# A change to a kernel

A Trainium2 kernel in raw Bass. Each change is traced through the code before it is run; then its result is given, and at the end why.

## The inputs

The reference program's inputs, by name, type and shape:

~~~text
x: float32 [100000, 64]
src: int32 [25000]
dst: int32 [25000]
edge_attr_32: float32 [25000, 32]
L0_gnn_W1: float32 [64, 128]
L0_gnn_b1: float32 [128]
L0_gnn_W2: float32 [128, 64]
L0_gnn_b2: float32 [64]
L1_gnn_W1: float32 [5, 64, 128]
L1_gnn_b1: float32 [5, 128]
L1_gnn_W2: float32 [5, 128, 64]
L1_gnn_b2: float32 [5, 64]
L1_gnn_We1: float32 [5, 32, 64]
L1_gnn_be1: float32 [5, 64]
L1_gnn_We2: float32 [5, 64, 64]
L1_gnn_be2: float32 [5, 64]
L1_gnn_res_w: float32 [5]
L1_gnn_dot_scale: float32 [5]
L1_gnn_ln_g: float32 [5, 64]
L1_gnn_ln_b: float32 [5, 64]
~~~

## The kernel

This version passes the check below. Parts that the changes do not touch are left out, as marked.

~~~python
import concourse.bass as bass
from concourse import mybir
from contextlib import ExitStack, contextmanager
fp32 = mybir.dt.float32
i32 = mybir.dt.int32
ALU = mybir.AluOpType
ACT = mybir.ActivationFunctionType
AX = mybir.AxisListType
N = 100000
E = 25000
F = 64
HID = 128
EF = 32
# ... lines 14 to 18 left out
ET = 8
# ... lines 20 to 22 left out
GRP = BE // 2
# ... lines 24 to 35 left out
W1_C, W2_C, E1_C, E2_C, G_C, B_C, BIAS_C = 0, 128, 192, 320, 448, 512, 576
WC = BIAS_C + 4
CREDIT = 4
class Body:
# ... lines 40 to 46 left out
    def at(self, back, skip=0):
        return self.value(("at", back, skip), (self.layer - skip) * self.count + self.i + 1 + CREDIT - back)
    now = property(lambda self: self.at(0))
    prev = property(lambda self: self.at(1))
# ... lines 51 to 56 left out
    def in2(self, m=1, more=0, skip=0):
        uses = (self.layer - skip) * ((self.count + 1 - self.u) // 2) + self.j * 2 + self.c // 2 + 1
        return self.value(("in2", m, more, skip), uses * (16 * m) + 16 * more)
    def in4(self, m=1, more=0, skip=0):
        uses = (self.layer - skip) * ((self.count + 3 - self.w) // 4) + self.j + self.c // 4 + 1
        return self.value(("in4", m, more, skip), uses * (16 * m) + 16 * more)
def staged(eng, count, *stages, layer=0):
    top = max(ahead for ahead, _ in stages)
    def beside(c, j, lo, hi):
        bodies = {}
        for ahead, step in stages:
            if lo <= c + ahead < hi:
                if ahead not in bodies:
                    bodies[ahead] = Body(eng, c + ahead, j, count, layer)
                step(bodies[ahead])
# ... lines 72 to 90 left out
def norm_moments(nc, dve, t, s, b, G, np_=P):
    st = t["st"][0:np_]
    dve.wait_ge(s["stats"], b.now)
    nc.vector.tensor_tensor(t["tw"][0:np_, 0:G], st[:, 0:G, 1], st[:, 0:G, 4], ALU.add)
    nc.vector.tensor_tensor(t["df"][0:np_, 0:G], st[:, 0:G, 1], st[:, 0:G, 4], ALU.subtract)
    nc.vector.tensor_tensor(t["m2"][0:np_, 0:G], st[:, 0:G, 2], st[:, 0:G, 5], ALU.add).then_inc(s["moms"], 1)
    dve.wait_ge(s["moms"], b.now)
    nc.vector.scalar_tensor_tensor(t["d2"][0:np_, 0:G], t["df"][0:np_, 0:G], 0.25, t["df"][0:np_, 0:G], ALU.mult, ALU.mult).then_inc(s["dsq"], 1)
    dve.wait_ge(s["dsq"], b.now)
    nc.vector.scalar_tensor_tensor(t["var"][0:np_, 0:G], t["m2"][0:np_, 0:G], 1.0 / F, t["d2"][0:np_, 0:G], ALU.mult, ALU.add).then_inc(s["var"], 1)
def norm_rstd(nc, act, t, s, b, G, epsc, np_=P):
    act.wait_ge(s["var"], b.now)
    nc.scalar.activation(t["ln"][0:np_, 0:G], t["var"][0:np_, 0:G], ACT.Ln, bias=epsc[0:np_, 0:1]).then_inc(s["logv"], 1)
    act.wait_ge(s["logv"], b.now)
    nc.scalar.activation(t["rs"][0:np_, 0:G], t["ln"][0:np_, 0:G], ACT.Exp, scale=-0.5).then_inc(s["rstd"], 1)
NORM_SEMS = ("stats", "moms", "dsq", "var", "logv", "rstd", "centred")
def norm_tiles(sb, G, name):
    t = {k: sb(f"{name}_{k}", [P, G]) for k in ("tw", "df", "m2", "d2", "var", "ln", "rs")}
    t["st"] = sb(f"{name}_st", [P, G, 6])
    t["ctr"] = sb(f"{name}_ctr", [P, G, F])
    return t
def gnn_kernel(nc, x, src, dst, ea, l0w1, l0b1, l0w2, l0b2, w1, b1, w2, b2, we1, be1, we2, be2,
# ... lines 113 to 120 left out
    ea_d = dram("ea_d", (EP, EF), fp32)
    eat_d = dram("eat_d", (BODIES, 2 * EF, GRP), fp32)
# ... lines 123 to 127 left out
    with ctx:
# ... lines 129 to 144 left out
        w10 = sb("w10", [P, HID])
# ... lines 146 to 148 left out
        wcur = sb("wcur", [P, WC])
# ... lines 150 to 158 left out
        PS = [ctx.enter_context(nc.psum_tensor(f"bank{i}", [P, 512], fp32)) for i in range(6)]
# ... lines 160 to 180 left out
def setup_edges(nc, v):
# ... lines 182 to 184 left out
    gcol, bcol, wall, wcur, rd, rds = (v[k] for k in ("gcol", "bcol", "wall", "wcur", "rd", "rds"))
    flags, PS, PS2 = v["flags"], v["PS"], v["PS2"]
    CH = 1280
    with semaphores(nc, "") as sem, ExitStack() as ctx:
# ... lines 189 to 211 left out
        s_ea = sb("s_ea", [P, EF])
# ... lines 213 to 228 left out
        def _(sp):
# ... lines 230 to 238 left out
            sp.dma_start(ea_d[E:EP, :].rearrange("(a b) f -> a (b f)", a=100), flags[0:100, 0:(EP - E) // 100 * EF]).then_inc(zeroed, 16)
# ... lines 240 to 346 left out
def load_weights(act, v, weights_in):
# ... lines 348 to 357 left out
    for l in range(L):
        t = wall[:, l, :]
        for h in (0, 1):
            loads.append((t[h * F:(h + 1) * F, W1_C:W1_C + HID], v["w1"][l]))
            loads.append((t[h * EF:(h + 1) * EF, E1_C + h * F:E1_C + (h + 1) * F], v["we1"][l]))
# ... lines 363 to 372 left out
def first_sums(nc, v):
    x, agg_d, src_d, dst_d, ea_d, eat_d, flag_d = (v[k] for k in ("x", "agg_d", "src_d", "dst_d", "ea_d", "eat_d", "flag_d"))
    ident, tril, spare, epsc, flags = (v[k] for k in ("ident", "tril", "spare", "epsc", "flags"))
    cen, ceng, cenb, gcol, bcol, wall, wcur, rd, rds = (v[k] for k in ("cen", "ceng", "cenb", "gcol", "bcol", "wall", "wcur", "rd", "rds"))
    dsti, srci, lasti, srcf = (v[k] for k in ("dsti", "srci", "lasti", "srcf"))
    PS = v["PS"]
# ... lines 379 to 381 left out
    with semaphores(nc, "fs_") as sem, ExitStack() as ctx:
# ... lines 383 to 387 left out
        ean = sb("ean", [P, 2, ET, EF])
        eat = sb("eat", [2 * EF, 2, GRP])
        G = sb("fs_G", [P, 2, ET, F])
# ... lines 391 to 397 left out
        first = sb("fs_first", [P, ET])
# ... lines 399 to 412 left out
        ea_in = [sem("ea_in0"), sem("ea_in1")]
# ... lines 414 to 424 left out
        def _(sp):
# ... lines 426 to 431 left out
            sp.dma_start(eat_d[0], flags[0:2 * EF, 0:GRP]).then_inc(eat_out[0], 16)
            sp.wait_ge(eat_out[0], 16)
            sp.dma_start(eat_d[1], flags[0:2 * EF, 0:GRP]).then_inc(eat_out[1], 16)
# ... lines 435 to 443 left out
            def load(b):
# ... lines 445 to 447 left out
                for a in (0, 1):
                    sp.dma_start(ean[:, b.u].rearrange("p (k a) f -> p a k f", a=2)[:, a],
                                 ea_d[bass.ds(b.i * BE + a * GRP, GRP), :].rearrange("(k p) f -> p k f", p=P)).then_inc(ea_in[b.u], 16)
# ... lines 451 to 453 left out
        def _(pool):
            pool.wait_ge(lists, 1)
            pool.wait_ge(g_clear, 1)
            def ready(b):
# ... lines 458 to 463 left out
            def add_one(k):
                def step(b):
                    pool.indirect_dma_start(out=agg_d, out_offset=bass.IndirectOffsetOnAxis(ap=addi[:, b.u, k:k + 1], axis=0),
                                            in_=sums[:, b.u, k, :], in_offset=None, compute_op=ALU.add).then_inc(one_added[k], 16)
                return step
            def gather_one(k):
                def step(b):
                    pool.indirect_dma_start(out=G[:, b.u, k, :], out_offset=None, in_=x,
                                            in_offset=bass.IndirectOffsetOnAxis(ap=gi[:, b.u, k:k + 1], axis=0),
                                            bounds_check=N - 1, oob_is_err=False).then_inc(gathered[b.u], 16)
                return step
            def landed(k):
                def step(b):
                    wait_apart(pool, passed, (one_added[k], b.value("adds", (b.i + 1) * 16)))
                return step
            def all_added(b):
                pool.sem_inc(s["added"], 1)
            steps = [(2, ready), (0, ready_to_add)]
# ... lines 482 to 485 left out
        def _(act):
            assert load_weights(act, v, weights_in) == LOADS
            nc.scalar.preload_act_table_set(ACT_SET)
            def front(b):
                act.wait_ge(s["ea_turned"], b.now)
                act.wait_ge(eat_out[b.u], b.in2())
                nc.scalar.copy(eat[:, b.u, :], PS[3][0:2 * EF, 0:GRP]).then_inc(s["eat_set"], 1)
# ... lines 493 to 503 left out
        def _(dve):
# ... lines 505 to 509 left out
            nc.vector.memset(G[:], 0.0).then_inc(g_clear, 1)
# ... lines 511 to 525 left out
            def front(b):
# ... lines 527 to 529 left out
                dve.wait_ge(s["selected"], b.prev)
# ... lines 531 to 542 left out
                nc.vector.scalar_tensor_tensor(first[:], cnt[:], 0.5, okm[:], ALU.is_lt, ALU.mult).then_inc(s["firsts"], 1)
                dve.wait_ge(s["firsts"], b.now)
                nc.vector.scalar_tensor_tensor(rel[:], sc[:], spare[:, 0:1], first[:], ALU.subtract, ALU.mult).then_inc(s["rels"], 1)
# ... lines 546 to 549 left out
                norm_stats(nc, dve, t, s, b, G[:, b.u], 0, ET).then_inc(s["stats"], 1)
                norm_moments(nc, dve, t, s, b, ET)
                nc.vector.scalar_tensor_tensor(t["ctr"][:], over(t["tw"][:], F), -0.5, G[:, b.u], ALU.mult, ALU.add).then_inc(s["centred"], 1)
                dve.wait_ge(s["centred"], b.now)
                dve.wait_ge(s["rstd"], b.now)
# ... lines 555 to 560 left out
            for l in range(L):
                nc.vector.tensor_scalar(wall[:, l, E2_C:E2_C + HID], wall[:, l, E2_C:E2_C + HID], rds[:, l:l + 1], None, ALU.mult)
                last = nc.vector.tensor_scalar(wall[:, l, BIAS_C + 3:BIAS_C + 4], wall[:, l, BIAS_C + 3:BIAS_C + 4], rds[:, l:l + 1], None, ALU.mult)
            link(last)
            nc.vector.tensor_copy(wcur[:], wall[:, 0, :])
# ... lines 566 to 568 left out
        def _(pe):
# ... lines 570 to 574 left out
            def front(b):
                wait_apart(pe, pe_passed, (ea_in[b.u], b.in2(2)), (s["eat_set"], b.prev))
                for k in range(ET // 2):
                    last = nc.tensor.transpose(PS[3][0:2 * EF, k * P:(k + 1) * P],
                                               ean[:, b.u, 2 * k:2 * k + 2, :].rearrange("p a f -> p (a f)"), ident[:])
                last.then_inc(s["ea_turned"], 1)
            def back(b):
                pe.wait_ge(s["act_in"], b.now)
                pe.wait_ge(s["summed"], b.prev)
# ... lines 584 to 589 left out
def first_mlp(nc, v):
# ... lines 591 to 595 left out
    with semaphores(nc, "fm_") as sem, ExitStack() as ctx:
# ... lines 597 to 612 left out
        looked = [v["pool_sem"](f"fm_looked{u}") for u in (0, 1)]
# ... lines 614 to 647 left out
        def _(dve):
# ... lines 649 to 655 left out
            def relu_norm(b):
                n = nparts(b)
                dve.wait_ge(s["centred"], b.now)
                dve.wait_ge(s["rstd"], b.now)
                nc.vector.scalar_tensor_tensor(H[0:n], t["ctr"][0:n], 0.0, over(t["rs"][0:n], F), ALU.max, ALU.mult).then_inc(s["act_in"], 1)
            def add_sums(b):
                n = nparts(b)
                dve.wait_ge(s["act_in"], b.now)
                dve.wait_ge(s["turned"], b.prev)
# ... lines 665 to 671 left out
            staged(dve, BLK, (2, front), (2, relu_norm), (2, add_sums), (0, back))
        @block.gpsimd
        def _(pool):
# ... lines 675 to 686 left out
            def look(b):
# ... lines 688 to 691 left out
                for k in range(ET):
                    pool.indirect_dma_start(out=pv[:, b.u, k:k + 1], out_offset=None, in_=map_d,
                                            in_offset=bass.IndirectOffsetOnAxis(ap=pi[:, b.u, k:k + 1], axis=0),
                                            bounds_check=N - 1, oob_is_err=False).then_inc(looked[b.u], 16)
            def found(b):
                pool.wait_ge(looked[b.u], b.in2(ET))
# ... lines 698 to 701 left out
        def _(act):
            nc.scalar.preload_act_table_set(ACT_SET)
            def rstd(b):
                norm_rstd(nc, act, t, s, b, NB, epsc, nparts(b))
            def turned(b):
                n = nparts(b)
                act.wait_ge(s["turned"], b.now)
                act.wait_ge(s["hidden"], b.prev)
                nc.scalar.copy(HT_[:, 0:4 * n], PS[0][:, 0:4 * n]).then_inc(s["turned_set"], 1)
            def back(b):
                n = nparts(b)
                act.wait_ge(s["hidden"], b.now)
                act.wait_ge(s["mlp"], b.prev)
                nc.scalar.activation(R[:, :, 0:4 * n], PS2[:].rearrange("p (a c) -> p a c", a=2)[:, :, 0:4 * n], ACT.Relu,
                                     bias=b10[:, 0:1]).then_inc(s["hidden_set"], 1)
            def out_turned(b):
                n = nparts(b)
                act.wait_ge(s["mlp"], b.now)
                act.wait_ge(s["natural"], b.prev)
                nc.scalar.activation(OT[:, 0:4 * n], PS[2][:, 0:4 * n], ACT.Identity, bias=b20[:, 0:1]).then_inc(s["out_set"], 1)
            staged(act, BLK, (1, turned), (0, out_turned), (2, rstd), (1, back))
        @block.tensor
        def _(pe):
            def turn(b):
                n = nparts(b)
                pe.wait_ge(s["with_sums"], b.now)
                pe.wait_ge(s["turned_set"], b.prev)
                for k in range(NB // 2):
                    last = nc.tensor.transpose(PS[0][:, k * n:(k + 1) * n],
                                               HA[0:n, 2 * k:2 * k + 2, :].rearrange("p a f -> p (a f)"), ident[0:n, 0:n])
                last.then_inc(s["turned"], 1)
            def up(b):
                n = nparts(b)
                pe.wait_ge(s["turned_set"], b.now)
                pe.wait_ge(s["hidden_set"], b.prev)
                for a in (0, 1):
                    last = nc.tensor.matmul(PS2[:, a * 512:a * 512 + 4 * n], w10[a * F:(a + 1) * F, :],
                                            HT_[a * F:(a + 1) * F, 0:4 * n], start=True, stop=True)
                last.then_inc(s["hidden"], 1)
            def back(b):
                n = nparts(b)
                pe.wait_ge(s["hidden_set"], b.now)
                pe.wait_ge(s["out_set"], b.prev)
# ... lines 745 to 747 left out
            def turn_back(b):
                n = nparts(b)
                pe.wait_ge(s["out_set"], b.now)
                pe.wait_ge(s["sum_set"], b.prev)
# ... lines 752 to 754 left out
            staged(pe, BLK, (1, turn), (0, back), (1, up), (0, turn_back))
def layers(nc, v):
    x1_d, map_d, st_d, st_rows, xd_d, eat_d, out = (v[k] for k in ("x1_d", "map_d", "st_d", "st_rows", "xd_d", "eat_d", "out"))
    ident, cen, avg, ceng, cenb, epsc, gcol, bcol = (v[k] for k in ("ident", "cen", "avg", "ceng", "cenb", "epsc", "gcol", "bcol"))
    wall, wcur, flags, srci, dsti, lasti, pidx = (v[k] for k in ("wall", "wcur", "flags", "srci", "dsti", "lasti", "pidx"))
    PS, PS2 = v["PS"], v["PS2"]
    NORMS = L + 1
    S2 = 2 * ET
    with semaphores(nc, "ly_", clear=False) as sem, ExitStack() as ctx:
        def sb(name, shape, dt=fp32):
            return ctx.enter_context(nc.sbuf_tensor("ly_" + name, shape, dt))
        X1 = sb("X1", [P, 4, S2, F])
        ST = sb("ST", [P, 4, S2, F])
        NS = sb("NS", [P, 2, S2, F])
        EAT = sb("EAT", [2 * EF, 4, GRP])
# ... lines 770 to 777 left out
        zi = sb("zi", [P, S2, F])
        gi = sb("gi", [P, 4, S2], i32)
        li = sb("li", [P, 2, ET], i32)
        XD = sb("XD", [P, 2, ET, F])
        t0 = norm_tiles(lambda n, s_, *a: sb(n, s_, *a), S2, "t0")
        t1 = norm_tiles(lambda n, s_, *a: sb(n, s_, *a), S2, "t1")
# ... lines 784 to 793 left out
        looked = [v["pool_sem"](f"looked{w}") for w in range(4)]
        ea_in = [sem(f"ea_in{w}") for w in range(4)]
# ... lines 796 to 800 left out
        edge_sems = ("idx", "turned", "xt", "e_up", "e1", "e1_leaky", "hidden", "hb", "hb_leaky", "e_down", "e2", "mlp", "msg", "scan_a",
                     "shift_a", "carb", "scan_b", "shift_b", "car", "back", "sum", "scaled", "gained", "done")
        s = {k: sem(k) for k in edge_sems + NORM_SEMS}
        s0 = {k: sem("first_" + k) for k in NORM_SEMS + ("ready",)}
        sl = {k: sem("last_" + k) for k in ("idx", "final", "gone")}
        node_sems = ("in", "first", "aff", "out", "sum")
        norm_sems = tuple((k, q) for q in range(NORMS) for k in ("centred", "squared", "var", "log", "rstd", "normed"))
# ... lines 808 to 811 left out
        EDGE_IN, EDGE_OUT = PS[0], PS[1]
# ... lines 813 to 821 left out
        def row(c, G):
            return wcur[:, c:c + F].rearrange("p (o f) -> p o f", o=1).to_broadcast([P, G, F])
# ... lines 824 to 829 left out
        def all_layers(eng, begin, first, middle, last):
            staged(eng, BODIES, *first, layer=0)
            with eng.Fori(1, L - 1) as l:
                begin(l)
                staged(eng, BODIES, *middle, layer=l)
            begin(L - 1)
            staged(eng, BODIES, *last, layer=L - 1)
        @block.sync
        def _(sp):
# ... lines 839 to 851 left out
            def load_ea(b):
                sp.wait_ge(s["e_up"], b.oldest)
                sp.dma_start(EAT[:, b.w, :], eat_d[bass.ds(b.i, 1)].rearrange("o f c -> (o f) c")).then_inc(ea_in[b.w], 16)
            def load_state(b):
                sp.wait_ge(s["centred"], b.oldest)
                sp.dma_start(ST[:, b.w].rearrange("p g f -> p (g f)"), st_d[before_rows(b), :]).then_inc(st_in[b.w], 16)
            def load_nodes(b):
                sp.wait_ge(sn["sum"], b.oldest)
                sp.dma_start(XN[0:CP, b.w], x1_d[node_rows(b), :].rearrange("(p g) f -> p g f", g=NB)).then_inc(xn_in[b.w], 16)
            def load_targets(b):
                sp.wait_ge(sl["gone"], b.at(2, L - 1))
                sp.dma_start(XD[:, b.u].rearrange("p g f -> p (g f)"), xd_d[bass.ds(b.i * P, P), :]).then_inc(xd_in[b.u], 16)
            def store_targets(b):
                sp.wait_ge(x1_in[b.w], b.in4(S2))
                sp.dma_start(xd_d[bass.ds(b.i * P, P), :], X1[:, b.w, ET:, :].rearrange("p g f -> p (g f)")).then_inc(xd_out[b.w], 16)
            def store_first(b):
                sp.wait_ge(s["done"], b.now)
                sp.dma_start(st_d.rearrange("(r a) f -> a r f", r=2)[bass.ds(b.i * P, P)],
                             NS[:, b.u].rearrange("p (o g) f -> p o (g f)", o=1).to_broadcast([P, 2, S2 * F])).then_inc(st_out[b.u], 16)
            def store_state(b):
                sp.wait_ge(s["done"], b.now)
                sp.dma_start(st_d[state_rows(b), :], NS[:, b.u].rearrange("p g f -> p (g f)")).then_inc(st_out[b.u], 16)
            def store_nodes(b):
                sp.wait_ge(sn["sum"], b.now)
                sp.dma_start(out[node_rows(b), :].rearrange("(p g) f -> p g f", g=NB), ON[0:CP, b.u]).then_inc(on_out[b.u], 16)
            def begin(l):
                for u in (0, 1):
                    sp.wait_ge(st_out[u], l * (16 * ((BODIES + 1 - u) // 2)) + 16)
                if isinstance(l, int):
                    for w in range(4):
                        sp.wait_ge(xd_out[w], 16 * ((BODIES + 3 - w) // 4) + 16)
            all_layers(sp, begin,
                       [(4, load_ea), (4, load_nodes), (3, store_targets), (0, store_first), (1, store_nodes)],
                       [(4, load_ea), (4, load_state), (4, load_nodes), (0, store_state), (1, store_nodes)],
                       [(4, load_ea), (4, load_state), (1, load_targets)])
        @block.gpsimd
        def _(pool):
            pool.wait_ge(cleared, 1)
            def first_idx(b):
                pool.wait_ge(s0["centred"], b.oldest)
                nc.gpsimd.tensor_copy(gi[:, b.w, 0:ET], srci[:, bass.ds(b.i * ET, ET)])
                nc.gpsimd.tensor_copy(gi[:, b.w, ET:], dsti[:, bass.ds(b.i * ET, ET)]).then_inc(s["idx"], 1)
            def gather_x1(b):
                wait_apart(pool, passed, (s["idx"], b.now), (xd_out[b.w], b.in4()))
                for k in range(S2):
                    pool.indirect_dma_start(out=X1[:, b.w, k, :], out_offset=None, in_=x1_d,
                                            in_offset=bass.IndirectOffsetOnAxis(ap=gi[:, b.w, k:k + 1], axis=0),
                                            bounds_check=N - 1, oob_is_err=False).then_inc(x1_in[b.w], 16)
            def idx(b):
                pool.wait_ge(s["turned"], b.oldest)
                nc.gpsimd.tensor_copy(gi[:, b.w, 0:ET], pidx[:, bass.ds((b.layer + 1) % 2, 1), bass.ds(b.i * ET, ET)].rearrange("p o k -> p (o k)")).then_inc(s["idx"], 1)
            def look(b):
                wait_apart(pool, passed, (s["idx"], b.now), (st_in[b.w], b.in4(skip=1)))
                for k in range(ET):
                    pool.indirect_dma_start(out=ST[:, b.w, k, :], out_offset=None, in_=st_rows,
                                            in_offset=bass.IndirectOffsetOnAxis(ap=gi[:, b.w, k:k + 1], axis=0),
                                            bounds_check=2 * ROWS - 1, oob_is_err=False).then_inc(looked[b.w], 16)
            def gain(b):
                pool.wait_ge(s["scaled"], b.now)
                nc.gpsimd.tensor_tensor(zi[:], zi[:], row(G_C, S2), ALU.mult).then_inc(s["gained"], 1)
            def shift(b):
                pool.wait_ge(s["gained"], b.now)
                pool.wait_ge(st_out[b.u], b.in2())
                nc.gpsimd.tensor_tensor(NS[:, b.u], zi[:], row(B_C, S2), ALU.add).then_inc(s["done"], 1)
            def last_idx(b):
                nc.gpsimd.tensor_copy(li[:, b.u, :], lasti[:, bass.ds(b.i * ET, ET)]).then_inc(sl["idx"], 1)
            def scatter(b):
                wait_apart(pool, passed, (sl["idx"], b.at(0, L - 1)), (sl["final"], b.at(0, L - 1)))
                for k in range(ET):
                    pool.indirect_dma_start(out=out, out_offset=bass.IndirectOffsetOnAxis(ap=li[:, b.u, k:k + 1], axis=0),
                                            in_=XD[:, b.u, k, :], in_offset=None,
                                            bounds_check=N - 1, oob_is_err=False).then_inc(scattered[b.u], 16)
            def scattered_all(b):
                pool.wait_ge(scattered[b.u], b.in2(ET, skip=L - 1))
                pool.sem_inc(sl["gone"], 1)
            def begin(l):
                pool.wait_ge(weights, l + 1)
                if isinstance(l, int):
                    for u in (0, 1):
                        pool.wait_ge(on_out[u], 16 * (L - 1) * ((BODIES + 1 - u) // 2) + 16)
            all_layers(pool, begin, [(0, gain), (0, shift), (4, first_idx), (4, gather_x1)],
                       [(0, gain), (0, shift), (3, idx), (3, look)],
# ... lines 934 to 943 stand in the diff
                    last.then_inc(s["turned"], 1)
# ... lines 945 to 957 stand in the diff
                    if a == 1:
                        last.then_inc(s["hidden"], 1)
                return step
            def e_down(b):
                pe.wait_ge(s["e1_leaky"], b.now)
                nc.tensor.matmul(EDGE_IN[:], wcur[:, E2_C:E2_C + HID], E1[:], start=True, stop=True).then_inc(s["e_down"], 1)
            def down(b):
                pe.wait_ge(s["hb_leaky"], b.now)
                pe.wait_ge(s["sum"], b.prev)
                for a in (0, 1):
                    last = nc.tensor.matmul(EDGE_OUT[a * F:(a + 1) * F, :], wcur[:, W2_C:W2_C + F], HB[:, a, :], start=True, stop=True)
                last.then_inc(s["mlp"], 1)
            def shift_a(b):
                wait_apart(pe, pe_passed, (s["scan_a"], b.now))
                nc.tensor.matmul(EDGE_OUT[F:P, 0:1], ident[0:F, 0:F], AG[0:F, GRP - 1:GRP], start=True, stop=True).then_inc(s["shift_a"], 1)
            def shift_b(b):
                wait_apart(pe, pe_passed, (s["scan_b"], b.now))
                nc.tensor.matmul(EDGE_OUT[0:F, 0:1], ident[F:P, F:P], AG[F:P, GRP - 1:GRP], start=True, stop=True).then_inc(s["shift_b"], 1)
            def turn_back(b):
                pe.wait_ge(s["car"], b.now)
                for k in range(ET // 2):
                    last = nc.tensor.transpose(EDGE_OUT[:, k * P:(k + 1) * P], AG[:, k * P:(k + 1) * P], ident[:])
                last.then_inc(s["back"], 1)
            def n_in(b):
                pe.wait_ge(xn_in[b.w], b.in4())
                pe.wait_ge(sn[("normed", 4)], b.of(AHEAD[4] - AHEAD[0] - 1))
                for k in range(NB // 2):
                    last = nc.tensor.transpose(CENTRED[1][:, k * CP:(k + 1) * CP],
                                               XN[0:CP, b.w, 2 * k:2 * k + 2, :].rearrange("p a f -> p (a f)"), ident[0:CP, 0:CP])
                last.then_inc(sn["in"], 1)
            def n_c(q):
                def step(b):
                    if q:
                        pe.wait_ge(sn[("normed", q - 1)], b.now)
                        pe.wait_ge(*bank_free(q, b, "normed"))
                    else:
                        pe.wait_ge(sn["first"], b.now)
                    nc.tensor.matmul(CENTRED[PAIR[q]][:, 0:CC], cen[:] if q < 2 else ceng[:, q - 2, :], Y[:, q, :],
                                     start=True, stop=True).then_inc(sn[("centred", q)], 1)
                return step
            def n_v(q):
                def step(b):
                    pe.wait_ge(sn[("squared", q)], b.now)
                    pe.wait_ge(*bank_free(q, b, "log"))
                    if q == CHAIN_STEPS[0][0]:
                        pe.wait_ge(sn["sum"], b.of(AHEAD[NORMS - 1] - AHEAD[q] - 1))
                    nc.tensor.matmul(VAR[PAIR[q]][:, 0:CC], avg[:], SQ[:, PAIR[q], :], start=True, stop=True).then_inc(sn[("var", q)], 1)
                return step
            def n_out(b):
                pe.wait_ge(sn["aff"], b.now)
                pe.wait_ge(sn[("log", 1)], b.of(AHEAD[1] - AHEAD[NORMS - 1]))
                for k in range(NB // 2):
                    last = nc.tensor.transpose(VAR[0][0:CP, k * P:(k + 1) * P], FT[:, k * CP:(k + 1) * CP], ident[:])
                last.then_inc(sn["out"], 1)
            def begin(l):
# ... lines 1013 to 1023 stand in the diff
            def bias(c):
                return wcur[:, BIAS_C + c:BIAS_C + c + 1]
            def xt(b):
                act.wait_ge(s["turned"], b.now)
                act.wait_ge(s["hidden"], b.prev)
                nc.scalar.copy(XT[:], EDGE_IN[:]).then_inc(s["xt"], 1)
            def e1(b):
                act.wait_ge(s["e_up"], b.now)
                act.wait_ge(s["e_down"], b.prev)
                nc.scalar.activation(E1[:], EDGE_IN[:], ACT.Identity, bias=bias(1)).then_inc(s["e1"], 1)
            def hb(b):
                act.wait_ge(s["hidden"], b.now)
                act.wait_ge(s["mlp"], b.prev)
                nc.scalar.activation(HB[:].rearrange("p a c -> p (a c)"), PS2[:], ACT.Identity, bias=bias(0)).then_inc(s["hb"], 1)
            def e2(b):
                act.wait_ge(s["e_down"], b.now)
                act.wait_ge(s["msg"], b.prev)
                nc.scalar.activation(E2[:], EDGE_IN[:], ACT.Identity, bias=bias(3)).then_inc(s["e2"], 1)
            def rstd0(b):
                norm_rstd(nc, act, t0, s0, b, S2, epsc)
            def rstd(G):
                return lambda b: norm_rstd(nc, act, t1, s, b, G, epsc)
            def n_first(b):
                act.wait_ge(sn["in"], b.now)
                nc.scalar.copy(Y[:, 0, :], CENTRED[1][:, 0:CC]).then_inc(sn["first"], 1)
            def n_q(q):
                def step(b):
                    act.wait_ge(sn[("centred", q)], b.now)
                    shift = 0.0 if q < 2 else cenb[:, q - 2:q - 1]
                    nc.scalar.activation(SQ[:, PAIR[q], :], CENTRED[PAIR[q]][:, 0:CC], ACT.Square, bias=shift).then_inc(sn[("squared", q)], 1)
                return step
            def n_r(q):
# ... lines 1056 to 1061 stand in the diff
            def n_aff(b):
                act.wait_ge(sn[("normed", NORMS - 1)], b.now)
                act.wait_ge(sn["out"], b.prev)
                nc.scalar.activation(FT[:], Y[:, NORMS, :], ACT.Identity, bias=bcol[:, L - 1:L], scale=gcol[:, L - 1:L]).then_inc(sn["aff"], 1)
            def begin(l):
# ... lines 1067 to 1076 stand in the diff
            nc.vector.memset(X1[:], 0.0)
            nc.vector.memset(NS[:], 0.0)
            nc.vector.memset(ON[:], 0.0)
            nc.vector.memset(CAR[:], 0.0).then_inc(cleared, 1)
            nc.vector.tensor_scalar(pidx[:, 1, :], pidx[:, 0, :], float(ROWS), None, ALU.add).then_inc(weights, 1)
            def enter(b):
                dve.wait_ge(x1_in[b.w], b.in4(S2))
                norm_stats(nc, dve, t0, s0, b, X1[:, b.w], 0, S2).then_inc(s0["stats"], 1)
                norm_moments(nc, dve, t0, s0, b, S2)
                nc.vector.scalar_tensor_tensor(t0["ctr"][:], over(t0["tw"][:], F), -0.5, X1[:, b.w], ALU.mult, ALU.add).then_inc(s0["centred"], 1)
            def entered(b):
                dve.wait_ge(s0["centred"], b.now)
                dve.wait_ge(s0["rstd"], b.now)
                dve.wait_ge(s["turned"], b.older)
                nc.vector.scalar_tensor_tensor(ST[:, b.w], t0["ctr"][:], 0.0, over(t0["rs"][:], F), ALU.max, ALU.mult).then_inc(s0["ready"], 1)
            def e1_leaky(b):
                dve.wait_ge(s["e1"], b.now)
                nc.vector.scalar_tensor_tensor(E1[:], E1[:], SLOPE, E1[:], ALU.mult, ALU.max).then_inc(s["e1_leaky"], 1)
            def hb_leaky(b):
                dve.wait_ge(s["hb"], b.now)
                nc.vector.scalar_tensor_tensor(HB[:], HB[:], SLOPE, HB[:], ALU.mult, ALU.max).then_inc(s["hb_leaky"], 1)
            def msg(b):
                dve.wait_ge(s["mlp"], b.now)
                dve.wait_ge(s["e2"], b.now)
                nc.vector.scalar_tensor_tensor(MSG[:], EDGE_OUT[:], wcur[:, BIAS_C + 2:BIAS_C + 3], E2[:], ALU.add, ALU.mult).then_inc(s["msg"], 1)
            def scan_a(b):
                dve.wait_ge(s["msg"], b.now)
                dve.wait_ge(s["car"], b.prev)
                dve.wait_ge(s["back"], b.prev)
                nc.vector.tensor_tensor_scan(AG[0:F, :], flags[0:F, bass.ds(b.i * GRP, GRP)], MSG[0:F, :], CAR[0:F, 0:1],
                                             ALU.mult, ALU.add).then_inc(s["scan_a"], 1)
            def scan_b(b):
                dve.wait_ge(s["shift_a"], b.now)
                nc.vector.tensor_copy(CARB[F:P, :], EDGE_OUT[F:P, 0:1]).then_inc(s["carb"], 1)
                dve.wait_ge(s["carb"], b.now)
                nc.vector.tensor_tensor_scan(AG[F:P, :], flags[F:P, bass.ds(b.i * GRP, GRP)], MSG[F:P, :], CARB[F:P, 0:1],
                                             ALU.mult, ALU.add).then_inc(s["scan_b"], 1)
            def car(b):
                dve.wait_ge(s["shift_b"], b.now)
                nc.vector.tensor_copy(CAR[0:F, :], EDGE_OUT[0:F, 0:1]).then_inc(s["car"], 1)
            def stats_sources(ready):
                def step(b):
                    dve.wait_ge(*ready(b))
                    dve.wait_ge(s["var"], b.prev)
                    norm_stats(nc, dve, t1, s, b, ST[:, b.w], 0, ET)
                return step
            def add_sums(b):
                dve.wait_ge(s["back"], b.now)
                nc.vector.tensor_tensor(ST[:, b.w, ET:, :].rearrange("p g f -> p (g f)"), EDGE_OUT[:],
                                        ST[:, b.w, ET:, :].rearrange("p g f -> p (g f)"), ALU.add).then_inc(s["sum"], 1)
            def norm_in(lo, G):
                def step(b):
                    dve.wait_ge(s["sum"], b.now)
                    for g in range(ET):
                        last = nc.vector.bn_stats(t1["st"][:, g + (ET if lo == 0 else 0), :], ST[:, b.w, ET + g, :])
                    last.then_inc(s["stats"], 1)
                    norm_moments(nc, dve, t1, s, b, G)
                return step
            def norm_centre(lo, G):
                def step(b):
                    nc.vector.scalar_tensor_tensor(t1["ctr"][:, 0:G], over(t1["tw"][:, 0:G], F), -0.5, ST[:, b.w, lo:, :],
                                                   ALU.mult, ALU.add).then_inc(s["centred"], 1)
                return step
            def norm_scale(G):
                def step(b):
                    dve.wait_ge(s["centred"], b.now)
                    dve.wait_ge(s["rstd"], b.now)
                    dve.wait_ge(s["done"], b.prev)
                    nc.vector.tensor_tensor(zi[:, 0:G], t1["ctr"][:, 0:G], over(t1["rs"][:, 0:G], F), ALU.mult).then_inc(s["scaled"], 1)
                return step
            def norm_gain(G):
                def step(b):
                    dve.wait_ge(s["scaled"], b.now)
                    nc.vector.tensor_tensor(zi[:, 0:G], zi[:, 0:G], row(G_C, G), ALU.mult).then_inc(s["gained"], 1)
                return step
            def norm_last(b):
                dve.wait_ge(s["gained"], b.now)
                nc.vector.tensor_tensor(zi[:, ET:, :], zi[:, 0:ET], row(B_C, ET), ALU.add).then_inc(s["done"], 1)
                dve.wait_ge(s["done"], b.now)
                dve.wait_ge(xd_in[b.u], b.in2(skip=L - 1))
                nc.vector.tensor_tensor(XD[:, b.u], XD[:, b.u], zi[:, ET:, :], ALU.add).then_inc(sl["final"], 1)
            def n_y(q):
                def step(b):
                    dve.wait_ge(sn[("rstd", q)], b.now)
                    shift = 0.0 if q < 2 else cenb[:, q - 2:q - 1]
                    nc.vector.scalar_tensor_tensor(Y[:, q + 1, :], CENTRED[PAIR[q]][:, 0:CC], shift, RV[:, PAIR[q], :],
                                                   ALU.add if q else ALU.max, ALU.mult).then_inc(sn[("normed", q)], 1)
                return step
            def n_sum(b):
                dve.wait_ge(sn["out"], b.now)
                dve.wait_ge(on_out[b.u], b.in2())
                nc.vector.tensor_tensor(ON[0:CP, b.u].rearrange("p g f -> p (g f)"), VAR[0][0:CP, :],
                                        XN[0:CP, b.w].rearrange("p g f -> p (g f)"), ALU.add).then_inc(sn["sum"], 1)
            def begin(l):
                dve.wait_ge(s["done"], l * BODIES + CREDIT)
                if isinstance(l, int):
                    nc.vector.tensor_copy(wcur[:], wall[:, l, :]).then_inc(weights, 1)
                else:
                    nc.vector.tensor_copy(wcur[:], wall[:, bass.ds(l, 1), :].rearrange("p o c -> p (o c)")).then_inc(weights, 1)
            ready = lambda b: (s0["ready"], b.now)
            found = lambda b: (looked[b.w], b.in4(ET, skip=1))
# ... lines 1178 to 1188 stand in the diff
_OUTS = [((100000, 64), 'float32')]
def kernel(**inputs):
    import numpy as _np
    import concourse.bacc as _bacc
    from concourse import mybir as _mybir
    from concourse.bass_utils import run_bass_kernel_spmd as _run
    nc = _bacc.Bacc("TRN2", target_bir_lowering=False, num_devices=1)
    arrays, args = {}, []
    for name in _INS:
        a = _np.ascontiguousarray(inputs[name])
        arrays[f"in_{name}_dram"] = a
        args.append(nc.dram_tensor(f"in_{name}_dram", a.shape, _mybir.dt.from_np(a.dtype), kind="ExternalInput").ap())
    for i, (shape, dtype) in enumerate(_OUTS):
        dt = _mybir.dt.from_np(_np.dtype(dtype))
        args.append(nc.dram_tensor(f"out_{i}_dram", shape, dt, kind="ExternalOutput").ap())
    gnn_kernel(nc, *args)
    r = _run(nc, [arrays], core_ids=[0])
    got = tuple(r.results[0][f"out_{i}_dram"] for i in range(len(_OUTS)))
    return got[0]
~~~

## The check

Each version is built for the chip and then run in the instruction-level simulator with its race detector on. The run must end, and the outputs must be finite and agree with the reference within bounds. A version can fail by a data race, a semaphore race, a deadlock, NaN or inf, wrong values, a read of memory that it has not written, or a refusal by the build. The simulator fills memory that was never written with NaN and refuses most reads of bytes that still belong to an earlier tile.

## Change 1, to the kernel above

~~~diff
--- before.py
+++ after.py
@@ -934,10 +934,10 @@
                        [(0, last_idx), (0, scatter), (3, idx), (3, look), (0, scattered_all)])
         @block.tensor
         def _(pe):
-            def turn(ready):
+            def turn(ready, first=True):
                 def step(b):
                     pe.wait_ge(*ready(b))
-                    pe.wait_ge(s["e2"], b.prev)
+                    pe.wait_ge(s["e2"], b.prev if first else b.now)
                     for k in range(ET // 2):
                         last = nc.tensor.transpose(EDGE_IN[:, k * P:(k + 1) * P],
                                                    ST[:, b.w, 2 * k:2 * k + 2, :].rearrange("p a f -> p (a f)"), ident[:])
@@ -945,13 +945,17 @@
                 return step
             turn_first = turn(lambda b: (s0["ready"], b.now))
             turn_next = turn(lambda b: (looked[b.w], b.in4(ET, skip=1)))
-            def e_up(b):
-                pe.wait_ge(ea_in[b.w], b.in4())
-                pe.wait_ge(s["xt"], b.now)
-                nc.tensor.matmul(EDGE_IN[:], wcur[0:2 * EF, E1_C:E1_C + HID], EAT[:, b.w, :], start=True, stop=True).then_inc(s["e_up"], 1)
+            turn_last = turn(lambda b: (looked[b.w], b.in4(ET, skip=1)), first=False)
+            def e_up(first):
+                def step(b):
+                    pe.wait_ge(ea_in[b.w], b.in4())
+                    pe.wait_ge(s["xt"], b.prev if first else b.now)
+                    nc.tensor.matmul(EDGE_IN[:], wcur[0:2 * EF, E1_C:E1_C + HID], EAT[:, b.w, :], start=True, stop=True).then_inc(s["e_up"], 1)
+                return step
             def up(a):
                 def step(b):
                     if a == 0:
+                        pe.wait_ge(s["xt"], b.now)
                         pe.wait_ge(s["hb"], b.prev)
                     last = nc.tensor.matmul(PS2[:, a * GRP:(a + 1) * GRP], wcur[a * F:(a + 1) * F, W1_C:W1_C + HID],
                                             XT[a * F:(a + 1) * F, :], start=True, stop=True)
@@ -1013,11 +1017,11 @@
                 pe.wait_ge(weights, l + 1)
             def order(turn, nodes):
                 if not nodes:
-                    return [(1, down), (2, turn), (1, shift_a), (2, e_up), (1, shift_b), (2, up(0)), (2, up(1)), (1, turn_back), (2, e_down)]
-                return [(2, n_c(2)), (1, down), (3, n_in), (2, n_v(2)), (3, n_c(0)), (2, turn), (3, n_v(0)),
-                        (1, n_c(5)), (2, e_up), (1, shift_a), (1, n_v(5)), (2, n_c(3)), (2, up(0)), (1, shift_b), (2, n_v(3)),
+                    return [(1, down), (2, e_up(True)), (1, shift_a), (2, e_down), (1, shift_b), (2, turn), (1, turn_back), (2, up(0)), (2, up(1))]
+                return [(2, n_c(2)), (2, turn), (3, n_in), (2, n_v(2)), (3, n_c(0)), (1, down), (3, n_v(0)),
+                        (1, n_c(5)), (2, e_up(False)), (1, shift_a), (1, n_v(5)), (2, n_c(3)), (2, up(0)), (1, shift_b), (2, n_v(3)),
                         (3, n_c(1)), (2, up(1)), (3, n_v(1)), (2, n_c(4)), (1, turn_back), (2, e_down), (2, n_v(4)), (1, n_out)]
-            all_layers(pe, begin, order(turn_first, True), order(turn_next, True), order(turn_next, False))
+            all_layers(pe, begin, order(turn_first, True), order(turn_next, True), order(turn_last, False))
         @block.scalar
         def _(act):
             nc.scalar.preload_act_table_set(ACT_SET)
@@ -1056,6 +1060,9 @@
                 def step(b):
                     act.wait_ge(sn[("var", q)], b.now)
                     nc.scalar.activation(LV[:, PAIR[q], :], VAR[PAIR[q]][:, 0:CC], ACT.Ln, bias=epsc[:, 0:1]).then_inc(sn[("log", q)], 1)
+                return step
+            def n_e(q):
+                def step(b):
                     act.wait_ge(sn[("log", q)], b.now)
                     nc.scalar.activation(RV[:, PAIR[q], :], LV[:, PAIR[q], :], ACT.Exp, scale=-0.5).then_inc(sn[("rstd", q)], 1)
                 return step
@@ -1067,10 +1074,11 @@
                 act.wait_ge(weights, l + 1)
             def order(first, G, nodes):
                 if not nodes:
-                    return [(0, rstd(G)), (2, xt), (2, e1), (2, hb), (2, e2)]
-                return ([(2, n_q(2)), (0, rstd(G)), (3, n_first), (2, n_r(2)), (3, n_q(0)), (2, xt), (3, n_r(0)), (1, n_q(5)), (2, e1),
-                         (1, n_r(5))] + first + [(2, n_q(3)), (1, n_aff), (2, n_r(3)), (3, n_q(1)), (3, n_r(1)), (2, hb),
-                                                 (2, n_q(4)), (2, n_r(4)), (2, e2)])
+                    return [(0, rstd(G)), (2, e1), (2, e2), (2, xt), (2, hb)]
+                return ([(2, n_q(2)), (0, rstd(G)), (3, n_first), (2, xt), (2, n_r(2)), (3, n_q(0)), (2, n_e(2)), (3, n_r(0)), (1, n_q(5)),
+                         (3, n_e(0)), (2, e1), (1, n_r(5)), (2, n_q(3)), (1, n_e(5))] + first +
+                        [(2, n_r(3)), (3, n_q(1)), (2, n_e(3)), (1, n_aff), (3, n_r(1)), (2, n_q(4)), (3, n_e(1)), (2, hb),
+                         (2, n_r(4)), (2, n_e(4)), (2, e2)])
             all_layers(act, begin, order([(3, rstd0)], S2, True), order([], S2, True), order([], ET, False))
         @block.vector
         def _(dve):
@@ -1178,11 +1186,11 @@
             def order(enter_, entered_, sources):
                 return ([(1, msg), (0, norm_scale(S2)), (2, n_y(2)), (1, scan_a), (1, stats_sources(sources)), (3, n_y(0))] + enter_ +
                         [(1, scan_b), (1, n_y(5)), (2, e1_leaky), (1, car)] + entered_ +
-                        [(2, n_y(3)), (3, n_y(1)), (2, hb_leaky), (1, add_sums), (1, norm_in(0, S2)), (2, n_y(4)), (1, n_sum),
+                        [(2, n_y(3)), (3, n_y(1)), (2, hb_leaky), (1, add_sums), (2, n_y(4)), (1, norm_in(0, S2)), (1, n_sum),
                          (1, norm_centre(0, S2))])
             all_layers(dve, begin, order([(3, enter)], [(3, entered)], ready), order([], [], found),
                        [(1, msg), (0, norm_scale(ET)), (1, scan_a), (0, norm_gain(ET)), (2, e1_leaky), (1, scan_b), (0, norm_last), (1, car),
-                        (2, hb_leaky), (1, add_sums), (1, norm_in(ET, ET)), (1, norm_centre(ET, ET))])
+                        (1, add_sums), (1, norm_in(ET, ET)), (1, norm_centre(ET, ET)), (2, hb_leaky)])
 _INS = ['x', 'src', 'dst', 'edge_attr_32', 'L0_gnn_W1', 'L0_gnn_b1', 'L0_gnn_W2', 'L0_gnn_b2', 'L1_gnn_W1',
         'L1_gnn_b1', 'L1_gnn_W2', 'L1_gnn_b2', 'L1_gnn_We1', 'L1_gnn_be1', 'L1_gnn_We2', 'L1_gnn_be2',
         'L1_gnn_res_w', 'L1_gnn_dot_scale', 'L1_gnn_ln_g', 'L1_gnn_ln_b']
~~~

### Trace

1. Hunks in order.
- `turn` gains `first`; it selects `s["e2"]` at `b.prev` or `b.now`. Bank `EDGE_IN = PS[0]`.
- New `turn_last`; `e_up` becomes a factory with `s["xt"]` at `b.prev` or `b.now`; `up(0)` gains a wait on `s["xt"]`, `b.now`.
- PE orders: in the node layers `turn` moves ahead of `down`; the last layer becomes e_up, e_down, turn, up.
- `n_r` is split into `n_r` (Ln into `LV`) and `n_e` (Exp into `RV`).
- ACT orders: xt earlier, Ln and Exp interleaved, `n_aff` later; last layer e1, e2, xt, hb.
- DVE orders: `n_y(4)` before `norm_in`; in the last layer `hb_leaky` goes last.

Below, Z = c, Y = c+1, X = c+2, V = c+3 in trip c.

2. Bank PS[0] inside the last layer. Per body the writes are e_up, e_down, turn and the ACT reads are e1, e2, xt. Does each write follow the read before it? e_down waits `e1_leaky` now, which waited `e1`. turn_last waits `e2` now. The next e_up waits `xt` prev, the last reader of the previous body. Each read waits the write's own semaphore (`e_up`, `e_down`, `turned`). The rotation is complete.

3. The layer seam. For body 0 of layer L-1, e_up(True) waits `xt` at (L-1)*BODIES+4, the xt of the last middle-layer body. The last reader there was e2, so the xt wait alone would leave e2 against the matmul. PE `begin` first does `pe.wait_ge(weights, l + 1)`. DVE raises `weights` after `dve.wait_ge(s["done"], l * BODIES + CREDIT)`. The last `done` follows shift, gain, scaled, centred, sum, back, scan and msg, and msg waited `e2` now. So e2 is complete before e_up starts, and the chain runs through semaphores only.

4. Node layers, PS[0]. turn still waits e2 prev, e_up(False) waits xt now, e_down waits e1_leaky. The rotation is as before. The added xt wait in `up(0)` is redundant here. In the last layer it is what orders the XT read after the copy, since e_up no longer provides that.

5. XT, E1, E2, HB, PS2. xt(X) waits hidden(Y), e1(X) waits e_down(Y), e2(X) waits msg(Y), hb(X) waits mlp(Y), up(X) waits hb(Y). All these waits stand in the steps themselves, so moving the steps keeps the memory order. Only progress has to be checked.

6. Progress in the last layer, a middle trip.
- PE down(Y) needs hb_leaky(Y) and sum(Z), both of the previous trip. e_up(X) needs xt(Y), also previous.
- DVE msg(Y), norm_scale(Z), scan_a(Y) and norm_gain need mlp(Y) and rstd(Z); ACT gives rstd from the var of the previous trip.
- ACT e1(X) runs, and DVE e1_leaky(X). PE shift_a(Y) follows scan_a, then e_down(X). DVE scan_b(Y) has shift_a(Y).
- norm_last(Z) needs xd_in; load_targets(Z) ran in the previous trip and waited gone two bodies back.
- PE shift_b(Y) releases car(Y). ACT e2(X) has e_down(X) and msg(Y). PE turn(X) has e2(X), and looked(X), issued by Pool in trip c-1.
- turn_back(Y) has car(Y). add_sums(Y), norm_in and norm_centre run. ACT xt(X), PE up(X), ACT hb(X), then hb_leaky(X) last.

No wait points forward. The first trip, c = -2, runs only X = 0: e_up with the value of step 3, e1, e1_leaky, e_down, e2, turn, xt, up, hb, hb_leaky. In the final trip only Z steps remain: on ACT and DVE rstd, scale, gain, last, and on Pool last_idx, scatter, scattered_all.

7. Could turn before down starve Pool in a middle layer? gain(Z) waits scaled(Z), which needs msg(Y) and so down(Y), now behind turn(X). But turn(X) needs look(X), which Pool issues in trip c-1 behind gain(c-1) and shift(c-1); DVE raised scaled(c-1) in trip c-1. In layer 0 it needs ready(X), from entered in trip c-1. No cycle.

8. Progress of the node chain. `PAIR`, `CHAIN_STEPS` and `bank_free` are left out; n_in with CENTRED[1], n_out with VAR[0] and their waits fit the chain 2,0,5,3,1,4 with alternating slots.
- ACT n_q2, n_first, xt, n_r2, n_q0, n_e2: these need n_c2, n_in, turn, n_v2, n_c0, all before down on PE.
- n_r0 needs n_v0. n_q5 needs n_c5, which needs normed(2) from n_y2 after n_e2. n_e0 then feeds n_y0.
- n_q3 now stands before n_e5: centred(3) needs normed(0), and n_y0 is ahead of scan_b and n_y5 on DVE. Fine.
- n_q1 before n_e3: centred(1) needs n_y5, ahead of n_y3. Fine. PE reaches n_c1 after shift_b, which needs scan_b, earlier still.
- n_q4 before n_e1: centred(4) needs n_y3, ahead of n_y1. Fine. n_aff needs normed(5), also met.
- n_r4 needs n_v4 after turn_back(Y) and e_down(X). car(Y) and e1_leaky(X) precede n_y4 on DVE, so n_y4 ahead of norm_in gets rstd(4). add_sums is ahead of n_y4 and needs turn_back, which waits only car.

9. LV and RV reuse after the split. Slot 0 sees r2,e2,r5,e5,r1,e1; slot 1 sees r0,e0,r3,e3,r4,e4. No Ln overwrites an unread slot. As memory order: n_r5 waits var(5), behind squared(5), centred(5) and the freed bank, normed(2), which waited rstd(2), the completion of n_e2. The same chain protects RV from n_e5 against n_y2. n_e keeps its wait on `log`, so the same-engine Ln to Exp dependency is guarded.

10. VAR[0]: n_out waits log(1) of body V, raised by n_r1; n_e1 reads LV only. n_v(2) of the next trip waits `sum`. Moving n_aff later still precedes n_out through `aff`, and `out` prev guards FT.

11. ST and EAT recycling with the later turn. load_state for a body four on waits `centred`, which lies behind sum and back; turn_back of a body follows its own turn on PE, and PE matmuls complete in order. load_ea waits `e_up`. Pool idx waits `turned`. All hold.

12. DVE in the last layer: add_sums, norm_in and norm_centre before hb_leaky share no buffer with HB. `t1["ctr"]` was read by norm_scale(Z), whose `scaled` norm_gain awaited. No new operands, shapes or engines appear; `n_e` and `turn_last` are defined before use.

13. Weighing: no fault found. The riskiest new access is e_up(True) writing PS[0] at the seam, closed by `pe.wait_ge(weights, l + 1)` together with DVE's wait on `done`. The residual risk lies in the left-out `PAIR` and `bank_free`. The forecast is a pass.

Verdict before the run: it passes the check (chance of passing: 88 in 100).

### Result

The version passed the check.

## Why change 1 passed

A near version failed with a data race:

~~~text
RaceCondition: Single-core race (core 0)
WRITE(ly_XT) without proper synchronization with prior op READ(ly_XT) which is PE instruction #5091, but this WRITE is only synchronized with PE instructions through #5090.
Prior Instruction I-7500 :  PE Matmult wait:S[ly_hb]>=104 out=[dt.float32@banks67_set:[[1024, 128], [1, 512]]] in=[dt.float32@ly_XT_set:[[512, 64], [1, 512]], dt.float32@wcur_set:[[580, 64], [1, 128]]] start_tensor_calc=True stop_tensor_calc=True tile_size=(64, 128) tile_position=(0, 0) 
Current Instruction I-8980 : ACT TensorCopy wait:S[ly_hidden]>=104 out=[dt.float32@ly_XT_set:[[512, 128], [1, 512]]] in=[dt.float32@bank0_set:[[512, 128], [1, 512]]]  update:S[ly_xt]++1
~~~

From that version to this one:

~~~diff
--- before.py
+++ after.py
@@ -956,4 +956,5 @@
                 def step(b):
                     if a == 0:
+                        pe.wait_ge(s["xt"], b.now)
                         pe.wait_ge(s["hb"], b.prev)
                     last = nc.tensor.matmul(PS2[:, a * GRP:(a + 1) * GRP], wcur[a * F:(a + 1) * F, W1_C:W1_C + HID],
~~~

XT is most exposed in the last layer. `order(turn_last, False)` gives PE `(2, e_up(True)), ... (2, e_down), ... (2, turn), (1, turn_back), (2, up(0)), (2, up(1))`. Before the change, every `e_up` waited `s["xt"]`, `b.now` ahead of `up(0)` on the PE queue. Now `e_up(True)` waits only `b.prev`, so `up(0)` needs its own `pe.wait_ge(s["xt"], b.now)`. Its other wait, `s["hb"]` at `b.prev`, orders PS2, not this body's XT.

The near version differs in that line alone. Its message pairs PE I-7500, a matmul over 64 XT partitions at tile position (0, 0), with ACT I-8980, the copy from bank0 into XT. The matmul waits `ly_hb` >= 104 and the copy `ly_hidden` >= 104. Both are `b.prev` values: with GRP = 512 and 25 bodies, 4*25 + 0 + 1 + 4 - 1 = 104, the first body of layer 4, the last if L is 5 (L is left out; `n_c(5)` suggests it). The matmul could read XT before its own body's copy, and nothing ordered that copy after the read.

The rule comes from the message and the code: a reader on another engine needs a wait from which the write's completion follows.

The trace in hindsight. The forecast was right. Step 4 decided it: in the last layer the added wait "is what orders the XT read after the copy, since e_up no longer provides that". The near run confirms exactly this. Step 13 ranked the seam of `e_up(True)` as riskiest; its closure by `weights` and `done` recounts correctly, since the last body of the previous layer has `now` = (L-1)*BODIES + 4.



Steps 8 and 9, and part of step 10, rest on the left-out `PAIR`, `bank_free` and `CHAIN_STEPS`; the tie of n_c(5) to normed(2) is such a guess. The pass settles these doubts in the simulator, as well as progress in steps 6 and 7. Behaviour on a chip was not run.

To carry over. When a reorder weakens a wait in one step from `b.now` to `b.prev`, list the later steps on that engine's queue that relied on it, and check that each still stands behind a wait that covers the producer of what it reads.
